# A change to a kernel

A Trainium2 kernel in raw Bass. Each change is traced through the code before it is run; then its result is given, and at the end why.

## The inputs

The reference program's inputs, by name, type and shape:

~~~text
x: float32 [4, 512, 512]
itok_BxS_13_99985: int32 [4, 512]
ctx_2048: float32 [4, 512, 512]
mask_Bx1xS2_ff0: float32 [4, 1, 512]
L0_attn_Wl: float32 [512, 640]
L0_attn_bl: float32 [640]
L0_attn_Wr: float32 [512, 640]
L0_attn_br: float32 [640]
L0_attn_conv_w: float32 [4, 1, 640]
L0_attn_conv_b: float32 [640]
L0_attn_Wa: float32 [640, 640]
L0_attn_ba: float32 [640]
L0_attn_Wi: float32 [640, 640]
L0_attn_bi: float32 [640]
L0_attn_lam: float32 [640]
L0_attn_Wo: float32 [640, 512]
L0_attn_bo: float32 [512]
L0_ffn_router_w: float32 [64, 512]
L0_ffn_router_bias: float32 [64]
L0_ffn_gate_w: float32 [64, 128, 512]
L0_ffn_up_w: float32 [64, 128, 512]
L0_ffn_down_w: float32 [64, 512, 128]
L0_ffn_sh_gate_w: float32 [2, 512, 512]
L0_ffn_sh_up_w: float32 [2, 512, 512]
L0_ffn_sh_down_w: float32 [2, 512, 512]
L1_attn_Wq: float32 [512, 512]
L1_attn_Wk: float32 [512, 512]
L1_attn_Wv: float32 [512, 512]
L1_attn_Wo: float32 [512, 512]
L1_ffn_ln1_w: float32 [512]
L1_ffn_ln2_w: float32 [512]
L1_ffn_kv_d_w: float32 [512, 128]
L1_ffn_q_d_w: float32 [512, 128]
L1_ffn_k_u_w: float32 [128, 256]
L1_ffn_v_u_w: float32 [128, 512]
L1_ffn_q_u_w: float32 [128, 256]
L1_ffn_rope_k_w: float32 [512, 256]
L1_ffn_rope_q_w: float32 [128, 256]
L1_ffn_o_w: float32 [512, 512]
L1_ffn_sh_gate: float32 [512, 256]
L1_ffn_sh_up: float32 [512, 256]
L1_ffn_sh_down: float32 [256, 512]
L1_ffn_r_gate: float32 [7, 512, 256]
L1_ffn_r_up: float32 [7, 512, 256]
L1_ffn_r_down: float32 [7, 256, 512]
L1_ffn_router_w: float32 [512, 7]
L1_ffn_router_b: float32 [7]
~~~

## The kernel

This version passes the check below. Parts that the changes do not touch are left out, as marked.

~~~python
from contextlib import ExitStack, contextmanager
import numpy as np
import concourse.bass as bass
from concourse import mybir
P = 128
B, S, D = 4, 512, 512
TOKENS = B * S
TILES = TOKENS // P
KD = D // P
HID = 640
KH = HID // P
EPS = 1e-5
# ... lines 13 to 24 left out
    def after(self, instruction):
        self.n += 1
        instruction.then_inc(self.semaphore, 1)
        self.engine.wait_ge(self.semaphore, self.n)
# ... lines 29 to 35 left out
    first = numbers[0]
    for now, following in zip(numbers, numbers[1:] + [None]):
# ... lines 38 to 57 left out
W_BYTES = 4 * 4 * KD * D
WEIGHT_ROOM = (W_BYTES + 3 * 4 * KH * HID) // 4
def next_place(nc):
    return -(-nc.sbuf_base // 32) * 32
def rglru_layer(nc, d, x1, route, place, expert_sums, ident):
    with stage_of(nc) as ctx:
        def sb(name, shape, dt=F32):
            return ctx.enter_context(nc.sbuf_tensor("A_" + name, shape, dt))
        def sb_at(offset, name, shape, dt=F32):
            return nc.alloc_sbuf_tensor_at("A_" + name, shape, dt, offset=offset).ap()
        def sb_twice(name, shape, other, other_shape, dt=F32, other_dt=F32):
            offset = next_place(nc)
            return sb(name, shape, dt), sb_at(offset, other, other_shape, other_dt)
        def sem(name):
            return stage_semaphore(nc, ctx, "A_" + name)
# ... lines 73 to 80 left out
        wo = sb("wo", [P, KH, D])
        xT, x_lo = sb_twice("xT", [P, KD, S], "x_lo", [P, KD, S], other_dt=F32R)
# ... lines 83 to 95 left out
        ps = ctx.enter_context(nc.psum_tensor("A_ps", [P, 8, 512], F32))
        E, T = EXPERTS_B, TILES
        tok, tokf, myself = sb("tok", [P, T], I32), sb("tokf", [P, T]), sb("myself", [P, T], I32)
        before, ones, count_up = sb("before", [P, P]), sb("ones", [P, P]), sb("count_up", [P, TILES_B + 1])
# ... lines 100 to 124 left out
        wl_in, wa_in, wi_in, wo_in, bo_in = (sem(n) for n in ("wl_in", "wa_in", "wi_in", "wo_in", "bo_in"))
# ... lines 126 to 622 left out
EXPERTS_B = 4
# ... lines 624 to 626 left out
def tokenid_expert_layer(nc, d, x1, x2, c_scale, c_quant, route, ident):
    with stage_of(nc) as ctx:
        def sb(name, shape, dt=F32):
            return ctx.enter_context(nc.sbuf_tensor("B_" + name, shape, dt))
        def sem(name):
            return stage_semaphore(nc, ctx, "B_" + name)
# ... lines 633 to 635 left out
        _, w_hi, w_lo, who, row, tile_expert = route
# ... lines 637 to 645 left out
        ps = ctx.enter_context(nc.psum_tensor("B_ps", [P, 8, 512], F32))
# ... lines 647 to 703 left out
        def _(act):
# ... lines 705 to 730 left out
            for n in range(TILES_B + 1):
# ... lines 732 to 739 left out
                b, part = part_of_c(n + 1)
# ... lines 741 to 744 left out
        def _(pe):
            def turn_x(n):
# ... lines 747 to 802 left out
        def _(dve):
# ... lines 804 to 843 left out
            def quantise_c(b, part):
                now = c[:, b]
# ... lines 846 to 857 left out
            for n in range(TILES_B):
# ... lines 859 to 862 left out
                b, part = part_of_c(n)
# ... lines 864 to 877 left out
KF = F_SHARED // P
# ... lines 879 to 883 left out
def moe_layer(nc, d, x2, acc, sums, ident):
# ... lines 885 to 889 left out
    def step_of(n):
        unit, i = divmod(n, 2 * KF)
# ... lines 892 to 897 left out
    with stage_of(nc) as ctx:
        def sb(name, shape, dt=F32):
            return ctx.enter_context(nc.sbuf_tensor("C_" + name, shape, dt))
        def sem(name):
            return stage_semaphore(nc, ctx, "C_" + name)
# ... lines 903 to 905 left out
        ps = ctx.enter_context(nc.psum_tensor("C_ps", [P, 8, 512], F32))
        xT = sb("xT", [P, KD, TOKENS])
# ... lines 908 to 913 left out
        before, ones = sb("before", [P, P], BF16), sb("ones", [P, P], BF16)
# ... lines 915 to 922 left out
        neg_max, total = sb("neg_max", [P, GROUP]), sb("total", [P, GROUP])
        best, best_at, at = sb("best", [P, GROUP, 8]), sb("best_at", [P, GROUP, 8], U32), sb("at", [P, K_C, GROUP])
# ... lines 925 to 936 left out
        x_turned, xT_ready, logits_ready, max_ready, exp_ready, mask_ready, place_ready, placed, address_ready = (
# ... lines 938 to 945 left out
        sums_in, summed, var_ready, rstd_ready, shift_ready, normal = (
# ... lines 947 to 950 left out
        def _(sp):
# ... lines 952 to 975 left out
            for j, tiles in enumerate(LOADS):
                if j >= RING:
                    sp.wait_ge(summed, LOADS[j - RING][-1] + 1)
# ... lines 979 to 1028 left out
        def _(act):
            def keep_xT(b):
                for k in range(KD):
                    act.wait_ge(x_turned, b * KD + k + 1)
                    nc.scalar.copy(xT[:, k, b * S:(b + 1) * S], ps[:, 4 + k % 2, :]).then_inc(xT_ready, 1)
# ... lines 1034 to 1039 left out
            def shared_gate(n):
                unit, down, i = step_of(n)
                if not down:
# ... lines 1043 to 1046 left out
                    bank = 4 * (m % 2) if side_by_side(n) else 0
                    nc.scalar.activation(th_s[m % 2][:], ps[:, bank, :], ACT.Tanh, scale=0.5).then_inc(th_s_ready, 1)
            def turned(q):
# ... lines 1050 to 1052 left out
                nc.scalar.copy(xgT[q % 2][:], ps[:, 4, :].rearrange("p (k m) -> p k m", k=KD)).then_inc(xgT_ready, 1)
# ... lines 1054 to 1098 left out
        def _(pe):
            def turn_batch(b):
                pe.wait_ge(x_in[b], 16)
                for k in range(KD):
                    if b * KD + k >= 2:
                        pe.wait_ge(xT_ready, b * KD + k - 1)
# ... lines 1105 to 1108 left out
            def logits(b):
                pe.wait_ge(xT_ready, (b + 1) * KD)
# ... lines 1111 to 1124 left out
            def shared_step(n):
                unit, down, i = step_of(n)
                g, s = divmod(unit, SHARED)
                if not down:
                    m = unit * KF + i
                    two = side_by_side(n) and n != LATE
                    bank = 4 * (m % 2) if side_by_side(n) else 0
                    if n == 0:
                        pe.wait_ge(shared_in, 32)
                    pe.wait_ge(xT_ready, B * KD)
                    f = s * F_SHARED + i * P
                    for part, used, done in ((0, gu_ready, gate_s), (1, hs_ready, up_s)):
# ... lines 1137 to 1141 left out
                        last.then_inc(done, 1)
                else:
# ... lines 1144 to 1148 left out
                    for m in range(KF):
                        pe.wait_ge(hs_ready, unit * KF + (m + 1 if i == 0 else KF))
# ... lines 1151 to 1153 left out
            def turn(q):
# ... lines 1155 to 1225 left out
        def _(dve):
# ... lines 1227 to 1289 left out
            def shared_step(n):
                unit, down, i = step_of(n)
                if not down:
                    m = unit * KF + i
                    bank = 4 * (m % 2) if side_by_side(n) else 0
                    dve.wait_ge(th_s_ready, m + 1)
                    nc.vector.scalar_tensor_tensor(out=gu_s[:], in0=th_s[m % 2][:], scalar=1.0,
                                                   in1=ps[:, bank, :], op0=ALU.add, op1=ALU.mult).then_inc(gu_ready, 1)
                    dve.wait_ge(gu_ready, m + 1)
                    dve.wait_ge(up_s, m + 1)
                    if i == 0 and unit:
                        dve.wait_ge(down_s, unit * KF)
                    nc.vector.tensor_tensor(hs[:, i, :], gu_s[:], ps[:, bank + 1, :], ALU.mult).then_inc(hs_ready, 1)
# ... lines 1303 to 1322 left out
            def sum_rows(t):
# ... lines 1324 to 1326 left out
                nc.vector.tensor_tensor(acc[:, t, :], acc[:, t, :], sums_of(t, 1), ALU.add).then_inc(summed, 1)
                dve.wait_ge(summed, t + 1)
# ... lines 1329 to 1332 left out
            def shifts(part, first, n):
                dve.wait_ge(rstd_ready, part + 1)
# ... lines 1335 to 1395 left out
            shifts(4, 14, 2)
HEADS, DK = 32, 16
Q_RUNS, K_RUNS = ((0, 0, 3), (3, 0, 2), (5, 0, 1)), ((0, 0, 3), (3, 1, 2), (5, 2, 1))
# ... lines 1399 to 1406 stand in the diff
        n, b = i + 3, (i + 3) // 4
        if n < CHUNKS and n % 4 == 0:
            jobs += [("turn_x", 4 * b + t) for t in range(4)]
        if n < CHUNKS:
            jobs.append(("project", 2 * n))
        if i % 4 == 0 and i >= 4:
            jobs += [("turn_o", i - 4 + t) for t in range(4)]
        if n < CHUNKS:
            jobs.append(("project", 2 * n + 1))
        if i % 4 >= 2 and (i + 2) // 4 < B:
            jobs += [("values", (i + 2) // 4 * 4 + i % 4 * 2 - 4 + t) for t in (0, 1)]
        if i % 4 <= 1 and i >= 4:
            jobs += [("out", (i // 4 - 1) * 4 + i % 4 * 2 + t) for t in (0, 1)]
        return jobs
    order = [job for i in range(FIRST, LAST + 1) for job in jobs_of(i)]
# ... lines 1422 to 1435 stand in the diff
        def sb(name, shape, dt=F32):
            return ctx.enter_context(nc.sbuf_tensor("D_" + name, shape, dt))
# ... lines 1438 to 1451 stand in the diff
        pv, rden = sb("pv", [P, S]), sb("rden", [P, 4, 4])
        o = sb("o", [P, 4, D])
        oT = [sb(f"oT{t}", [P, KD, P]) for t in range(4)]
# ... lines 1455 to 1462 stand in the diff
        v_in_psum, v_ready, o_turned, oT_ready, out_ready, summed, var_ready, rstd_ready, y_ready = (
            sem(n) for n in ("v_in_psum", "v_ready", "o_turned", "oT_ready", "out_ready", "summed", "var_ready", "rstd_ready",
                             "y_ready"))
        scores_ready, max_ready, max_turned, m_hi_ready, m_rest_ready, m_mid_ready, m_lo_ready = (
            sem(n) for n in ("scores_ready", "max_ready", "max_turned", "m_hi_ready", "m_rest_ready", "m_mid_ready", "m_lo_ready"))
# ... lines 1468 to 1474 stand in the diff
            def write_parts(m):
                n = m // 2
                sp.wait_ge(lo_ready, m + 1)
                if n >= 4:
                    sp.wait_ge(scoresT_ready, 2 * SLOTS * (n - 3))
# ... lines 1480 to 1499 stand in the diff
            for i in range(FIRST, LAST + 1):
                n = i + 3
                if n < CHUNKS:
                    write_parts(2 * n)
                    write_parts(2 * n + 1)
                if 0 <= i + 1 < CHUNKS:
                    stack_maxima(i + 1)
                if n < CHUNKS:
                    restack(2 * n)
                    restack(2 * n + 1)
        @block.gpsimd
# ... lines 1511 to 1518 stand in the diff
                t = n % 4
                pool.wait_ge(var_ready, n + 1)
                nc.gpsimd.tensor_tensor(rstd[:, t:t + 1], mv[:, t, 1:2], power[:], ALU.pow).then_inc(rstd_ready, 1)
            def cut(n, s):
                kb, at = s % 4, n * SLOTS + s
                for pair in (0, 1):
                    now = probs[at % 2][:, 2 * pair:2 * pair + 2, :]
                    pool.wait_ge(exp_ready, 2 * at + pair + 1)
                    last = nc.gpsimd.affine_select(now[:, :, 0:P], now[:, :, 0:P], [[0, 2], [1, P]], ALU.is_ge, 0.0, base=0, channel_multiplier=-1)
# ... lines 1528 to 1531 left out
            for i in range(FIRST, LAST + 1):
                for s in range(SLOTS):
                    if 0 <= i < CHUNKS:
                        cut(i, s)
                    for at in (2 * s, 2 * s + 1):
                        for kind, n in done(i, at, 1, "out"):
                            inverse_deviation(n)
            for kind, n in done(LAST + 1, 0, 1, "out"):
                inverse_deviation(n)
        @block.scalar
        def _(act):
# ... lines 1543 to 1549 stand in the diff
                if m >= 2:
                    act.wait_ge(parted[m % 2], m // 2 * 16)
# ... lines 1552 to 1565 stand in the diff
                nc.scalar.copy(oT[n % 4][:], ps[:, number["turn_o", n] % 2, :].rearrange("p (k m) -> p k m", k=KD)).then_inc(oT_ready, 1)
            def exponentials(n, s):
                kb, at = s % 4, n * SLOTS + s
                w = 256 if kb < 3 else 128
                for pair in (0, 1):
                    unit = 2 * at + pair
                    act.wait_ge(scoresT_ready, unit + 1)
                    if pair == 0 and at >= 2:
                        act.wait_ge(pv_in_psum, at - 1)
                    nc.scalar.activation(probs[at % 2][:, 2 * pair:2 * pair + 2, 0:w],
                                         ps[:, 4 + unit % 3, :].rearrange("p (h q) -> p h q", h=2)[:, :, 0:w],
                                         ACT.Exp, scale=1.0 / np.sqrt(DK)).then_inc(exp_ready, 1)
            def high_maxima(n):
                act.wait_ge(max_turned, n + 1)
                if n:
                    act.wait_ge(m_stacked, 48 * n)
                nc.scalar.activation(m_hi[:], ps[0:HC * 4, 2, 0:P], ACT.Copy, scale=-1.0).then_inc(m_hi_ready, 1)
# ... lines 1583 to 1589 stand in the diff
                    for at in (2 * s, 2 * s + 1):
                        for kind, n in done(i, at, 2, "project"):
# ... lines 1592 to 1598 stand in the diff
                                keep_v(n)
                            else:
                                keep_oT(n)
                        if 0 <= i + 1 < CHUNKS and at == 12:
                            high_maxima(i + 1)
                        if 0 <= i + 1 < CHUNKS and at == 13:
                            middle_maxima(i + 1)
        @block.tensor
        def _(pe):
            def fill(kind, n, k):
                j = number[kind, n]
                bank = j % 2
                b, t = divmod(n, 4)
                if j >= 2 and (k == 0 or kind.startswith("turn")):
                    before, m = order[j - 2]
                    pe.wait_ge(evicted[before], m + 1)
                if kind == "turn_x":
                    for c in range(KD):
                        last = nc.tensor.transpose(ps[:, bank, c * P:(c + 1) * P], x[b][:, t, c * P:(c + 1) * P], ident[:])
                    last.then_inc(x_turned, 1)
                elif kind == "turn_o":
                    pe.wait_ge(o_ready, 8 * (b + 1))
                    for c in range(KD):
# ... lines 1622 to 1639 stand in the diff
                        pe.wait_ge(oT_ready, n + 1)
                        pe.wait_ge(wo_in, 16)
                    last = nc.tensor.matmul(ps[:, bank, :], oT[t][:, k, :], wo[:, k, :], start=(k == 0), stop=(k == KD - 1))
# ... lines 1643 to 1651 stand in the diff
                    pe.wait_ge(max_ready, unit - 1)
                first = 0 if t else 128
                for h in (0, 1):
                    head = c * HC + u % 4 * 2 + h
                    last = nc.tensor.matmul(ps[:, 2 + u % 2, h * 256 + first:(h + 1) * 256], q_stack[0:STACK, head, t * P:(t + 1) * P],
                                            k_stack[0:STACK, head, (t - 1) * P + first:(t + 1) * P],
                                            start=True, stop=True, skip_group_check=True)
                last.then_inc(scores_ready, 1)
            def turn_maxima(n):
# ... lines 1661 to 1667 stand in the diff
                    pe.wait_ge(ones_ready, 1)
                for pair in (0, 1):
                    unit = 2 * (n * SLOTS + s) + pair
                    if unit >= 3:
                        pe.wait_ge(exp_ready, unit - 2)
                    bank = ps[:, 4 + unit % 3, :]
                    for h in (0, 1):
                        head = c * HC + 4 * g + 2 * pair + h
                        last = nc.tensor.matmul(bank[:, h * 256:h * 256 + w], k_stack[:, head, kb * P:(kb + 1) * P],
                                                q_stack[:, head, kb * P:kb * P + w], start=True, stop=True, skip_group_check=True)
                    last.then_inc(scoresT_ready, 1)
            def times_v(at):
                n, s = divmod(at, SLOTS)
                b, c, g, kb = n // 4, n % 4, s // 4, s % 4
                w = 256 if kb < 3 else 128
                pe.wait_ge(cut_ready, 2 * at + 2)
                if kb == 0:
                    pe.wait_ge(v_ready, 4 * (b + 1))
# ... lines 1686 to 1693 stand in the diff
                pe.wait_ge(pv_ready, group + 1)
                for t in range(4):
                    last = nc.tensor.transpose(ps[:, 7, t * P:(t + 1) * P], pv[:, t * P:(t + 1) * P], ident[:])
                last.then_inc(pv_turned, 1)
            for i in range(FIRST, LAST + 1):
                u = 0
                for s in range(SLOTS):
                    at = i * SLOTS + s
# ... lines 1702 to 1706 left out
                    many = MAXIMA[s] if 0 <= i + 1 < CHUNKS else 0
# ... lines 1708 to 1717 left out
                    if many > 2:
                        scores_for_max(i + 1, u + 2)
                    for piece in pieces_at[i, 2 * s + 1]:
                        fill(*piece)
                    u += many
        @block.vector
        def _(dve):
# ... lines 1725 to 1736 stand in the diff
                unit = n * 16 + u
                dve.wait_ge(scores_ready, unit + 1)
                if unit >= 2:
                    dve.wait_ge(max_ready, unit - 1)
                if u == 0 and n >= 2:
                    dve.wait_ge(max_turned, n - 1)
                for h in (0, 1):
                    head = u % 4 * 2 + h
                    now = ps[:, 2 + u % 2, h * 256 + first:(h + 1) * 256]
# ... lines 1746 to 1749 left out
            def rest_of_maxima(n):
                dve.wait_ge(m_hi_ready, n + 1)
                nc.vector.scalar_tensor_tensor(out=m_rest[:], in0=ps[0:HC * 4, 2, 0:P], scalar=-1.0, in1=m_hi[:],
                                               op0=ALU.mult, op1=ALU.subtract).then_inc(m_rest_ready, 1)
            def low_maxima(n):
                dve.wait_ge(m_mid_ready, n + 1)
                nc.vector.tensor_tensor(m_lo[:], m_rest[:], m_mid[:], ALU.subtract).then_inc(m_lo_ready, 1)
# ... lines 1757 to 1770 left out
            def add(n):
# ... lines 1772 to 1774 left out
                nc.vector.tensor_tensor(row, ps[:, number["out", n] % 2, :], row, ALU.add).then_inc(summed, 1)
                dve.wait_ge(summed, n + 1)
# ... lines 1777 to 1779 left out
            def normalise(n):
                b, t = divmod(n, 4)
                dve.wait_ge(rstd_ready, n + 1)
                row = x[b][:, t, :]
# ... lines 1784 to 1791 stand in the diff
                    if s % 4 == 1 and 4 <= slot <= CHUNKS * SLOTS + 1:
                        keep_o(slot // 4 - 1)
# ... lines 1794 to 1799 stand in the diff
                            add(n)
                        for kind, n in done(i, at, 2, "out"):
                            normalise(n)
                        if 0 <= i + 1 < CHUNKS:
# ... lines 1804 to 1818 left out
def fp8_layer(nc, d, x, amax_row, c_scale, c_quant, ident, late, first_normed, load_constants):
    with stage_of(nc) as ctx:
        def sb(name, shape, dt=F32):
            return ctx.enter_context(nc.sbuf_tensor("E_" + name, shape, dt))
        def sem(name):
            return stage_semaphore(nc, ctx, "E_" + name)
# ... lines 1825 to 1827 left out
        wq, xq = sb("wq", [P, B, KD, D], BF16), [sb(f"xq{j}", [P, 4, D], BF16) for j in (0, 1)]
# ... lines 1829 to 1835 left out
        ps = ctx.enter_context(nc.psum_tensor("E_ps", [P, 4, 512], F32))
        mask_in, w_in = (sem(n) for n in ("mask_in", "w_in"))
        amax_ready, all_ready, scale_ready, inverse_ready, ident_ready = (
            sem(n) for n in ("amax_ready", "all_ready", "scale_ready", "inverse_ready", "ident_ready"))
        scaled, xq_ready, turned_ready, xqT_ready, out_ready, masked, summed, mean_ready, squared, var_ready, rstd_ready, shift_ready, y_ready = (
            sem(n) for n in ("scaled", "xq_ready", "turned_ready", "xqT_ready", "out_ready", "masked", "summed", "mean_ready", "squared",
# ... lines 1842 to 1848 left out
        def _(sp):
            for b in range(B):
                sp.dma_start(mask[:, b, :], d["mask"][b].partition_broadcast(P)).then_inc(mask_in, 16)
            for b in range(B):
                sp.dma_start(wq[:, b].rearrange("p k n -> p (k n)"), c_quant[b]).then_inc(w_in, 16)
# ... lines 1854 to 1864 left out
        def _(act):
# ... lines 1866 to 1869 left out
            def keep_turned(b):
                for k in range(KD):
# ... lines 1872 to 1874 left out
                    nc.scalar.copy(xqT[b % 2][:, k, :], turned[:, k, 0:S]).then_inc(xqT_ready, 1)
# ... lines 1876 to 1912 left out
        def _(pe):
# ... lines 1914 to 1916 left out
            for b in range(B):
# ... lines 1918 to 1926 left out
                for t in range(4):
                    if b:
                        pe.wait_ge(summed, (b - 1) * 4 + t + 1)
# ... lines 1930 to 1934 left out
        def _(dve):
# ... lines 1936 to 1947 left out
            def quantise(b):
# ... lines 1949 to 1956 left out
                nc.vector.tensor_tensor(xq[b % 2][:].rearrange("p t n -> p (t n)"), w[:], g[:], ALU.subtract).then_inc(xq_ready, 1)
                dve.wait_ge(xq_ready, b + 1)
            def add_mask(b):
                if b == 0:
                    dve.wait_ge(mask_in, 16 * B)
                nc.vector.tensor_tensor(x[:, b * 4:b * 4 + 4, :], x[:, b * 4:b * 4 + 4, :],
                                        mask[:, b:b + 1, :].to_broadcast([P, 4, D]), ALU.add).then_inc(masked, 1)
            def add_up(b):
                dve.wait_ge(masked, b + 1)
                for i in range(4):
                    t = b * 4 + i
                    dve.wait_ge(out_ready, t + 1)
                    nc.vector.scalar_tensor_tensor(out=x[:, t, :], in0=ps[:, i, :], scalar=inverse[:], in1=x[:, t, :],
                                                   op0=ALU.mult, op1=ALU.add, accum_out=sums[:, t:t + 1]).then_inc(summed, 1)
                    dve.wait_ge(summed, t + 1)
# ... lines 1972 to 2009 left out
NH, HD, RD, LAT = 16, 32, 16, 128
# ... lines 2011 to 2016 left out
def latent_layer(nc, d, acc, amax_row, c_scale, c_quant, ident, out):
    with stage_of(nc) as ctx:
        def sb(name, shape, dt=F32):
            return ctx.enter_context(nc.sbuf_tensor("G_" + name, shape, dt))
# ... lines 2021 to 2035 left out
        with ExitStack() as constants:
            def const(name, shape, dt=F32):
                return constants.enter_context(nc.sbuf_tensor("F_" + name, shape, dt))
            def sem(name):
                return stage_semaphore(nc, constants, "F_" + name)
            turn, mask32, rope, half_rows = const("turn", [P, P]), const("mask32", [P, P]), const("rope", [P, 2, S]), const("half_rows", [P, 2])
# ... lines 2042 to 2044 left out
            w_kr, w_vu, wo = const("w_kr", [P, KD, 2, P]), const("w_vu", [P, D]), const("wo", [P, KD, D])
            router, bias = const("router", [P, KD, N_EXPERTS - 1]), const("bias", [N_EXPERTS - 1, 1])
            late = address_all[:, 0:TILES].bitcast(F32), address_all[:, TILES:2 * TILES].bitcast(F32), at_all[:, :, 0]
            ln1_in, low_in, rope_in, features_in, v_in, mask_in, wo_in, choice_in, places_in = (sem(n) for n in (
                "ln1_in", "low_in", "rope_in", "features_in", "v_in", "mask_in", "wo_in", "choice_in", "places_in"))
            def load_constants(sp):
# ... lines 2051 to 2058 left out
                sp.dma_start(mask32[:], d["causal_mask"]).then_inc(mask_in, 16)
                sp.dma_start(w_vu[:], d["lat_vu"]).then_inc(v_in, 16)
                sp.dma_start(wo[:], d["lat_o"].rearrange("(k p) n -> p k n", p=P)).then_inc(wo_in, 16)
# ... lines 2062 to 2072 left out
def latent_attention(nc, d, weights, arrivals, late, ctx, acc, hT, at_all, ident, ln2, spare, shared, places, choices, table, sums, normed):
    CHUNKS = B * GROUP
    FIRST, LAST, SLOTS = -3, CHUNKS, 6
# ... lines 2076 to 2079 left out
    WIDTH = (512, 384, 384)
    def jobs_of(i):
        def front(b):
            return [("turn_x", 4 * b + k) for k in range(KD)] + [("low", 2 * b), ("low", 2 * b + 1)]
        def features(b, half):
            n = 4 * b + 2 * half
            return [("rope", n), ("rope", n + 1), ("turn", n), ("nope", n), ("turn", n + 1), ("nope", n + 1)]
        def values(b):
            return [("values", 4 * b + t) for t in range(4)]
        def outs(b):
            return [("out", 4 * b + t) for t in range(4)]
        def choice(b):
            return [("turn_h", 4 * b + t) for t in range(4)] + [("logits", b), ("turn_z", b)]
        def gates(u, m):
            return [("gate", MF * u + m), ("up", MF * u + m)]
        def downs(u):
            return [("down", 4 * u + t) for t in range(4)]
        if i < 0:
            return (front(0), features(0, 0), values(0))[i - FIRST]
        b, k = divmod(i, GROUP)
        ahead = b + 1 < B
        if b == B:
            h = choice(b - 1)
            return gates(1, 0)[:1] + outs(b - 1) + gates(1, 0)[1:] + h[:4] + gates(1, 1) + h[4:] + downs(1) + [("count", b - 1)]
        if k == 0:
            return features(b, 1)[3:] + outs(b - 1) if b else features(0, 1)
        if k == 1:
            return (front(b + 1) if ahead else gates(0, 0)) + (choice(b - 1) if b else [])
        if not ahead:
            return gates(0, 1) + [("count", b - 1)] if k == 2 else downs(0)
        return features(b + 1, 0) + ([("count", b - 1)] if b else []) + values(b + 1) if k == 2 else features(b + 1, 1)[:3]
# ... lines 2111 to 2113 left out
        return KD if kind in ("low", "out", "logits", "gate", "up") or (kind == "rope" and n % 2) else 1
    COST = {"turn_x": 0.44, "turn_h": 0.44, "turn_z": 0.3, "count": 0.4}
    LAST_AT = {"out": 0, "gate": 4, "up": 4, "turn_h": 5, "logits": 7, "turn_z": 8, "down": 8, "count": 11}
    pieces_at, done_at, order = {}, {}, []
    for i in range(FIRST, LAST + 1):
        pieces = [(kind, n, k) for kind, n in jobs_of(i) for k in range(pieces_of(kind, n))]
        total = sum(COST.get(p[0], 0.86) for p in pieces)
        spent, room = 0.0, 0.0
        for at in range(2 * SLOTS):
            room += ROOM[at % 4] / (sum(ROOM) * SLOTS / 2)
            now = []
# ... lines 2125 to 2138 left out
    number = {job: j for j, job in enumerate(order)}
    def done(i, at, late, *kinds):
        return [(kind, n) for kind, n in done_at.get((i - FIRST) * 2 * SLOTS + at - late, []) if kind in kinds]
# ... lines 2142 to 2149 left out
    def sb(name, shape, dt=F32):
        return ctx.enter_context(nc.sbuf_tensor("F_" + name, shape, dt))
    def sem(name):
        return stage_semaphore(nc, ctx, "F_" + name)
    turn, mask32, rope, half_rows, ln1, w_kvd, w_qd, w_qn, w_qr, w_kn, w_kr, w_vu, wo, router, bias = weights
    ln1_in, low_in, rope_in, features_in, v_in, mask_in, wo_in, choice_in, places_in = arrivals
# ... lines 2156 to 2162 left out
    xT = spare[:, 4 * D:4 * D + KD * S].rearrange("p (k q) -> p k q", k=KD)
# ... lines 2164 to 2171 left out
    probs = [sb(f"probs{u}", [P, GROUP, WIDTH[u]]) for u in range(3)]
# ... lines 2173 to 2188 left out
    total = sb("total", [P, 4, 1])
    ps = ctx.enter_context(nc.psum_tensor("F_ps", [P, 8, 512], F32))
    stored, m_stacked = sem("stored"), sem("m_stacked")
# ... lines 2192 to 2197 left out
    mean_ready, rms_ready, xn_ready, x_turned, xT_ready, low_in_psum, low_ready = (sem(n) for n in (
        "mean_ready", "rms_ready", "xn_ready", "x_turned", "xT_ready", "low_in_psum", "low_ready"))
    raw_in_psum, raw_ready, plain_ready, turned_in_psum, turned_taken, full_ready, nope_in_psum, nope_ready, feature_ready = (
        sem(n) for n in ("raw_in_psum", "raw_ready", "plain_ready", "turned_in_psum", "turned_taken", "full_ready", "nope_in_psum",
                         "nope_ready", "feature_ready"))
    v_in_psum, v_ready, out_ready, summed = (sem(n) for n in ("v_in_psum", "v_ready", "out_ready", "summed"))
    scores_ready, max_ready, max_turned, m_hi_ready, m_rest_ready, m_mid_ready, m_lo_ready = (sem(n) for n in (
        "scores_ready", "max_ready", "max_turned", "m_hi_ready", "m_rest_ready", "m_mid_ready", "m_lo_ready"))
    scoresT_ready, exp_ready, cut_ready, probs_read, pv_in_psum, oT_ready = (sem(n) for n in (
        "scoresT_ready", "exp_ready", "cut_ready", "probs_read", "pv_in_psum", "oT_ready"))
    dve_step = sem("dve_step")
    evicted = {"turn_x": xT_ready, "low": low_ready, "rope": raw_ready, "turn": turned_taken, "nope": nope_ready,
# ... lines 2210 to 2244 left out
    def _(pool):
# ... lines 2246 to 2280 left out
        for b in range(1, B):
            now = slice(4 * b, 4 * b + 4)
# ... lines 2283 to 2305 left out
    def _(act):
        def bank_of(kind, n):
            return ps[:, 6 + number[kind, n] % 2, :]
        def keep_xT(n):
            act.wait_ge(x_turned, n + 1)
            k = n % 4
            nc.scalar.activation(xT[:, k, :], bank_of("turn_x", n), ACT.Copy, scale=ln1[:, k:k + 1]).then_inc(xT_ready, 1)
# ... lines 2313 to 2395 left out
    def _(pe):
        def fill(kind, n, k):
            j = number[kind, n]
            bank = ps[:, 6 + j % 2, :]
# ... lines 2400 to 2543 left out
        for i in range(FIRST, LAST + 1):
            for s in range(SLOTS):
                unit = unit_in(i, s)
# ... lines 2547 to 2559 left out
    def _(dve):
        steps = Steps(dve, dve_step)
# ... lines 2562 to 2579 left out
            nc.vector.tensor_tensor(full[n % 2][:], bank_of("turn", n), rope[:, 1, :], ALU.mult).then_inc(turned_taken, 1)
# ... lines 2581 to 2676 left out
        def place(b):
            dve.wait_ge(counted, b + 1)
            now = slice(8 * b, 8 * b + 8)
            if b == B - 1:
                nc.vector.tensor_copy(totals[:], bank_of("count", b)[:, 8 * R:9 * R])
# ... lines 2682 to 2690 left out
        for b in range(1, B):
            now = slice(4 * b, 4 * b + 4)
# ... lines 2693 to 2747 left out
    def sb(name, shape, dt=F32):
        return ctx.enter_context(nc.sbuf_tensor("G_" + name, shape, dt))
    def sem(name):
        return stage_semaphore(nc, ctx, "G_" + name)
# ... lines 2752 to 2759 left out
    ps = ctx.enter_context(nc.psum_tensor("G_ps", [P, 8, 512], F32))
# ... lines 2761 to 2796 left out
        (gathered, x_turned, xT_ready, product1, tile_th_ready, tile_hid_ready, hid_turned, hidT_ready, product2, y_ready, stored) = (
            [sem(f"{n}{j}") for j in (0, 1)] for n in ("gathered", "x_turned", "xT_done", "product1_", "tile_th_ready",
                                                       "tile_hid_ready", "hid_turned", "hidT_ready", "product2_",
                                                       "tile_y", "stored"))
# ... lines 2801 to 2811 left out
        def done(i, c):
            return i + (c // 2 + 1)
# ... lines 2814 to 3081 left out
            def keep_xT(i, c):
                a = c % 2
                dve.wait_ge(x_turned[a], done(i, c))
                dve.wait_ge(product1[a], done_before(i, c))
                nc.vector.tensor_tensor(xgT[a][:], ps[:, a, :].rearrange("p (k m) -> p k m", k=KD),
                                        ln2[:].unsqueeze(2).to_broadcast([P, KD, P]), ALU.mult).then_inc(xT_ready[a], 1)
# ... lines 3088 to 3145 left out
def program(nc, d, out):
# ... lines 3147 to 3151 left out
    with ExitStack() as held:
# ... lines 3153 to 3155 left out
        w_lo = nc.alloc_sbuf_tensor_at("B_w_lo", [P, EXPERTS_B, KD, D], F32R, offset=place).ap()
        w_hi = nc.alloc_sbuf_tensor_at("B_w_hi", [P, EXPERTS_B, KD, D], F32R, offset=place + W_BYTES).ap()
        route = [w, w_hi, w_lo] + [held.enter_context(nc.sbuf_tensor("B_" + n, shape, I32)) for n, shape in (
# ... lines 3159 to 3214 left out
    turn = np.zeros((RD, RD), np.float32)
# ... lines 3216 to 3242 left out
~~~

## The check

Each version is built for the chip and then run in the instruction-level simulator with its race detector on. The run must end, and the outputs must be finite and agree with the reference within bounds. A version can fail by a data race, a semaphore race, a deadlock, NaN or inf, wrong values, a read of memory that it has not written, or a refusal by the build. The simulator fills memory that was never written with NaN and refuses most reads of bytes that still belong to an earlier tile.

## Change 1, to the kernel above

~~~diff
--- before.py
+++ after.py
@@ -1399,8 +1399,12 @@
 STACK = 6 * DK
 CHUNKS = 4 * B
 HC = HEADS // 4
+V_ROW = HEADS * (DK + 1) + DK - 1
 def window_attention_layer(nc, d, rows, amax_row, ident):
     FIRST, LAST, SLOTS = -3, CHUNKS + 1, 8
+    RING_D = 3
+    PIECES = {"turn_x": 1, "turn_o": 1, "project": 3 * KD, "values": 3 * KD, "out": KD}
+    COST = {"turn_x": 0.44, "turn_o": 0.44, "project": 0.23, "values": 0.23, "out": 0.86}
     MAXIMA = (3, 3, 3, 3, 2, 2, 0, 0)
     def jobs_of(i):
         jobs = []
@@ -1422,14 +1426,20 @@
     number = {job: j for j, job in enumerate(order)}
     pieces_at, done_at = {}, {}
     for i in range(FIRST, LAST + 1):
-        pieces = [(kind, n, k) for kind, n in jobs_of(i) for k in range(1 if kind.startswith("turn") else KD)]
+        pieces = [(kind, n, k) for kind, n in jobs_of(i) for k in range(PIECES[kind])]
         if i == CHUNKS:
             pieces = [None] * 4 + pieces
+        costs = [COST[piece[0]] if piece else COST["out"] for piece in pieces]
+        least = 2 * SLOTS * COST["out"] if i >= CHUNKS else 0.0
+        total, spent = max(sum(costs), least), 0.0
         for at in range(2 * SLOTS):
-            many = max(len(pieces), 2 * SLOTS)
-            now = [piece for piece in pieces[at * many // (2 * SLOTS):(at + 1) * many // (2 * SLOTS)] if piece]
+            now = []
+            while pieces and (at == 2 * SLOTS - 1 or spent + costs[0] / 2 <= (at + 1) * total / (2 * SLOTS)):
+                spent += costs.pop(0)
+                now.append(pieces.pop(0))
+            now = [piece for piece in now if piece]
             pieces_at[i, at] = now
-            done_at[(i - FIRST) * 2 * SLOTS + at] = [(kind, n) for kind, n, k in now if kind.startswith("turn") or k == KD - 1]
+            done_at[(i - FIRST) * 2 * SLOTS + at] = [(kind, n) for kind, n, k in now if k == PIECES[kind] - 1]
     def done(i, at, late, *kinds):
         return [(kind, n) for kind, n in done_at.get((i - FIRST) * 2 * SLOTS + at - late, []) if kind in kinds]
     with stage_of(nc) as ctx:
@@ -1438,14 +1448,19 @@
         def sem(name):
             return stage_semaphore(nc, ctx, "D_" + name)
         mask = sb("mask", [P, 256])
-        wq, wk, wv, wo = (sb(n, [P, KD, D]) for n in ("wq", "wk", "wv", "wo"))
+        def sb_twice(name):
+            offset = next_place(nc)
+            return sb(name, [P, KD, D]), nc.alloc_sbuf_tensor_at(f"D_{name}_lo", [P, KD, D], F32R, offset=offset).ap()
+        (wq, wq_lo), (wk, wk_lo), (wv, wv_lo) = (sb_twice(n) for n in ("wq", "wk", "wv"))
+        wq_hi, wk_hi, wv_hi = (sb(n, [P, KD, D], F32R) for n in ("wq_hi", "wk_hi", "wv_hi"))
+        wo = sb("wo", [P, KD, D])
         x = [rows[:, 4 * b:4 * b + 4, :] for b in range(B)]
-        xT = sb("xT", [P, KD, S])
+        xT_hi, xT_lo = sb("xT_hi", [P, KD, S], F32R), sb("xT_lo", [P, KD, S], F32R)
         parts = [sb(f"parts{j}", [P, 3, S], BF16) for j in (0, 1)]
         hi, mid, lo = ([parts[j][:, n, :] for j, n in enumerate(o)] for o in ((0, 2), (1, 1), (2, 0)))
-        rest = [sb(f"rest{j}", [P, S]) for j in (0, 1)]
-        q_stack, k_stack = sb("q_stack", [STACK + 3, HEADS, S], BF16), sb("k_stack", [STACK + 3, HEADS, S], BF16)
-        v = [sb(f"v{j}", [P, 4, HEADS, 2 * DK]) for j in (0, 1)]
+        rest = sb("rest", [P, S])
+        q_stack, k_stack = (sb(n, [STACK + 3, RING_D * HC, S], BF16) for n in ("q_stack", "k_stack"))
+        v = [sb(f"v{j}", [P, 4, V_ROW]) for j in (0, 1)]
         maxima = [sb(f"maxima{j}", [P, HC, 4]) for j in (0, 1)]
         m_hi, m_mid, m_lo, m_rest = (sb(n, [HC * 4, P], t) for n, t in (("m_hi", BF16), ("m_mid", BF16), ("m_lo", BF16), ("m_rest", F32)))
         probs = [sb(f"probs{j}", [P, 4, 256]) for j in (0, 1)]
@@ -1455,8 +1470,11 @@
         stats, mv, rstd, power = sb("stats", [P, 6]), sb("mv", [P, 4, 2]), sb("rstd", [P, 4]), sb("power", [P, 1])
         ps = ctx.enter_context(nc.psum_tensor("D_ps", [P, 8, 512], F32))
         parts_dram = nc.dram_tensor("qk_parts", (8, 3, P, S), BF16).ap()
-        mask_in, wq_in, wk_in, wv_in, wo_in = (sem(n) for n in ("mask_in", "wq_in", "wk_in", "wv_in", "wo_in"))
-        parted, stacked, m_stacked = [sem(f"parted{j}") for j in (0, 1)], [sem(f"stacked{c}") for c in range(4)], sem("m_stacked")
+        mask_in, wk_in, wv_in, wo_in = (sem(n) for n in ("mask_in", "wk_in", "wv_in", "wo_in"))
+        wq_in = [sem(f"wq_in{k}") for k in range(KD)]
+        wq_hi_ready, wk_hi_ready, wv_hi_ready, wq_lo_ready, wk_lo_ready, wv_lo_ready, xT_lo_ready = (sem(n) for n in (
+            "wq_hi_ready", "wk_hi_ready", "wv_hi_ready", "wq_lo_ready", "wk_lo_ready", "wv_lo_ready", "xT_lo_ready"))
+        parted, stacked, m_stacked = [sem(f"parted{j}") for j in (0, 1)], [sem(f"stacked{c}") for c in range(RING_D)], sem("m_stacked")
         ones_ready, v_cleared = sem("ones_ready"), sem("v_cleared")
         x_turned, xT_ready, qk_ready, hi_ready, rest_ready, mid_ready, lo_ready = (
             sem(n) for n in ("x_turned", "xT_ready", "qk_ready", "hi_ready", "rest_ready", "mid_ready", "lo_ready"))
@@ -1468,7 +1486,9 @@
         scoresT_ready, exp_ready, cut_ready, pv_in_psum, pv_ready, pv_turned, o_ready = (
             sem(n) for n in ("scoresT_ready", "exp_ready", "cut_ready", "pv_in_psum", "pv_ready", "pv_turned", "o_ready"))
         dve_step, pool_step = sem("dve_step"), sem("pool_step")
-        evicted = {"turn_x": xT_ready, "project": rest_ready, "values": v_ready, "turn_o": oT_ready, "out": summed}
+        evicted = {"turn_x": xT_lo_ready, "project": rest_ready, "values": v_ready, "turn_o": oT_ready, "out": summed}
+        def by_head(t):
+            return t[:, :, 0:HEADS * (DK + 1)].rearrange("p t (h e) -> p t h e", h=HEADS)
         block = ctx.enter_context(nc.Block(no_gpsimd_drain=True))
         @block.sync
         def _(sp):
@@ -1480,20 +1500,23 @@
                 sp.dma_start(parts_dram[m % 8].rearrange("r p t -> p r t"), parts[m % 2][:]).then_inc(parted[m % 2], 16)
             def restack(m):
                 stack, runs = (k_stack, K_RUNS) if m % 2 else (q_stack, Q_RUNS)
-                c = m // 2 % 4
+                n, c = m // 2, m // 2 % RING_D
+                if n >= RING_D:
+                    sp.wait_ge(scoresT_ready, 2 * SLOTS * (n - RING_D + 1))
                 sp.wait_ge(parted[m % 2], (m // 2 + 1) * 16)
                 for r, part, count in runs:
                     sp.dma_start(stack[r * DK:(r + count) * DK, c * HC:(c + 1) * HC, :],
                                  parts_dram[m % 8, part:part + count].rearrange("r (e h) t -> (r e) h t", e=DK)
                                  ).then_inc(stacked[c], 16)
             def stack_maxima(n):
-                c = n % 4
+                c = n % RING_D
                 for r, (part, part_ready) in enumerate(((m_hi, m_hi_ready), (m_mid, m_mid_ready), (m_lo, m_lo_ready))):
                     sp.wait_ge(part_ready, n + 1)
                     sp.dma_start(q_stack[STACK + r:STACK + r + 1, c * HC:(c + 1) * HC, :].rearrange("o h t -> o (h t)"),
                                  part[:]).then_inc(m_stacked, 16)
-            for w, n, arrived in ((wq, "Wq", wq_in), (wk, "Wk", wk_in)):
-                sp.dma_start(w[:], d["win_" + n].rearrange("(k p) n -> p k n", p=P)).then_inc(arrived, 16)
+            for k in range(KD):
+                sp.dma_start(wq[:, k, :], d["win_Wq"][k * P:(k + 1) * P, :]).then_inc(wq_in[k], 16)
+            sp.dma_start(wk[:], d["win_Wk"].rearrange("(k p) n -> p k n", p=P)).then_inc(wk_in, 16)
             sp.dma_start(mask[:], d["window_mask"][:, 0, 0, :]).then_inc(mask_in, 16)
             for w, n, arrived in ((wv, "Wv", wv_in), (wo, "Wo", wo_in)):
                 sp.dma_start(w[:], d["win_" + n].rearrange("(k p) n -> p k n", p=P)).then_inc(arrived, 16)
@@ -1511,8 +1534,8 @@
         def _(pool):
             steps = Steps(pool, pool_step)
             for j in (0, 1):
-                steps.after(nc.gpsimd.memset(v[j][:].rearrange("p t h e -> p (t h e)"), 0.0))
-                nc.gpsimd.memset(v[j][:, :, :, DK:DK + 1], 1.0).then_inc(v_cleared, 1)
+                steps.after(nc.gpsimd.memset(v[j][:].rearrange("p t r -> p (t r)"), 0.0))
+                nc.gpsimd.memset(by_head(v[j])[:, :, :, DK:DK + 1], 1.0).then_inc(v_cleared, 1)
             steps.after(nc.gpsimd.memset(power[:], -0.5))
             nc.gpsimd.memset(k_stack[STACK:STACK + 3, :, :], 1.0).then_inc(ones_ready, 1)
             def inverse_deviation(n):
@@ -1543,7 +1566,7 @@
             def keep_xT(n):
                 act.wait_ge(x_turned, n + 1)
                 t = n % 4
-                nc.scalar.copy(xT[:, :, t * P:(t + 1) * P],
+                nc.scalar.copy(xT_hi[:, :, t * P:(t + 1) * P],
                                ps[:, number["turn_x", n] % 2, :].rearrange("p (k m) -> p k m", k=KD)).then_inc(xT_ready, 1)
             def high(m):
                 act.wait_ge(qk_ready, m + 1)
@@ -1552,14 +1575,14 @@
                 nc.scalar.copy(hi[m % 2][:], ps[:, number["project", m] % 2, :]).then_inc(hi_ready, 1)
             def middle(m):
                 act.wait_ge(rest_ready, m + 1)
-                nc.scalar.copy(mid[m % 2][:], rest[m % 2][:]).then_inc(mid_ready, 1)
+                nc.scalar.copy(mid[m % 2][:], rest[:]).then_inc(mid_ready, 1)
             def keep_v(n):
                 b, t = divmod(n, 4)
                 act.wait_ge(v_in_psum, n + 1)
                 act.wait_ge(v_cleared, b % 2 + 1)
                 if b >= 2:
                     act.wait_ge(pv_in_psum, 4 * SLOTS * (b - 1))
-                nc.scalar.copy(v[b % 2][:, t, :, 0:DK],
+                nc.scalar.copy(by_head(v[b % 2])[:, t, :, 0:DK],
                                ps[:, number["values", n] % 2, :].rearrange("p (h e) -> p h e", h=HEADS)).then_inc(v_ready, 1)
             def keep_oT(n):
                 act.wait_ge(o_turned, n + 1)
@@ -1583,7 +1606,17 @@
             def middle_maxima(n):
                 act.wait_ge(m_rest_ready, n + 1)
                 nc.scalar.copy(m_mid[:], m_rest[:]).then_inc(m_mid_ready, 1)
+            def high_of(w_hi, w, arrived, w_hi_ready):
+                act.wait_ge(arrived, 16)
+                nc.scalar.copy(w_hi, w).then_inc(w_hi_ready, 1)
+            for n in range(4):
+                keep_xT(n)
+            for k in range(KD):
+                high_of(wq_hi[:, k, :], wq[:, k, :], wq_in[k], wq_hi_ready)
+            high_of(wk_hi[:], wk[:], wk_in, wk_hi_ready)
             for i in range(FIRST, LAST + 1):
+                if i == FIRST + 1:
+                    high_of(wv_hi[:], wv[:], wv_in, wv_hi_ready)
                 for s in range(SLOTS):
                     if 0 <= i < CHUNKS:
                         exponentials(i, s)
@@ -1592,7 +1625,8 @@
                             middle(n)
                         for kind, n in done(i, at, 0, "turn_x", "project", "values", "turn_o"):
                             if kind == "turn_x":
-                                keep_xT(n)
+                                if n >= 4:
+                                    keep_xT(n)
                             elif kind == "project":
                                 high(n)
                             elif kind == "values":
@@ -1622,18 +1656,32 @@
                         last = nc.tensor.transpose(ps[:, bank, c * P:(c + 1) * P], o[:, t, c * P:(c + 1) * P], ident[:])
                     last.then_inc(o_turned, 1)
                 elif kind == "project":
-                    w, c = (wk if n % 2 else wq), n // 2 % 4
+                    w_hi, w_lo, c = (wk_hi, wk_lo, n // 2 % 4) if n % 2 else (wq_hi, wq_lo, n // 2 % 4)
+                    part, q = divmod(k, KD)
                     if k == 0:
                         pe.wait_ge(xT_ready, 4 * (n // 8 + 1))
-                        pe.wait_ge(wk_in if n % 2 else wq_in, 16)
-                    last = nc.tensor.matmul(ps[:, bank, :], w[:, k, c * P:(c + 1) * P], xT[:, k, :], start=(k == 0), stop=(k == KD - 1))
-                    if k == KD - 1:
+                    if k < KD:
+                        pe.wait_ge(wk_hi_ready if n % 2 else wq_hi_ready, 1 if n % 2 else k + 1)
+                    if k == KD:
+                        pe.wait_ge(xT_lo_ready, 4 * (n // 8 + 1))
+                    if k == 2 * KD:
+                        pe.wait_ge(wk_lo_ready if n % 2 else wq_lo_ready, 1)
+                    last = nc.tensor.matmul(ps[:, bank, :], (w_lo if part == 2 else w_hi)[:, q, c * P:(c + 1) * P],
+                                            (xT_lo if part == 1 else xT_hi)[:, q, :], start=(k == 0), stop=(k == 3 * KD - 1))
+                    if k == 3 * KD - 1:
                         last.then_inc(qk_ready, 1)
                 elif kind == "values":
+                    part, q = divmod(k, KD)
                     if k == 0:
-                        pe.wait_ge(wv_in, 16)
-                    last = nc.tensor.matmul(ps[:, bank, :], xT[:, k, t * P:(t + 1) * P], wv[:, k, :], start=(k == 0), stop=(k == KD - 1))
-                    if k == KD - 1:
+                        pe.wait_ge(xT_ready, 4 * (b + 1))
+                        pe.wait_ge(wv_hi_ready, 1)
+                    if k == KD:
+                        pe.wait_ge(xT_lo_ready, 4 * (b + 1))
+                    if k == 2 * KD:
+                        pe.wait_ge(wv_lo_ready, 1)
+                    last = nc.tensor.matmul(ps[:, bank, :], (xT_lo if part == 1 else xT_hi)[:, q, t * P:(t + 1) * P],
+                                            (wv_lo if part == 2 else wv_hi)[:, q, :], start=(k == 0), stop=(k == 3 * KD - 1))
+                    if k == 3 * KD - 1:
                         last.then_inc(v_in_psum, 1)
                 else:
                     if k == 0:
@@ -1643,9 +1691,9 @@
                     if k == KD - 1:
                         last.then_inc(out_ready, 1)
             def scores_for_max(n, u):
-                t, c, unit = u // 4, n % 4, n * 16 + u
+                t, c, unit = u // 4, n % RING_D, n * 16 + u
                 if u == 0:
-                    pe.wait_ge(stacked[c], 16 * 6 * (n // 4 + 1))
+                    pe.wait_ge(stacked[c], 16 * 6 * (n // RING_D + 1))
                     if n:
                         pe.wait_ge(m_rest_ready, n)
                 if unit >= 2:
@@ -1661,7 +1709,7 @@
                 pe.wait_ge(max_ready, 16 * (n + 1))
                 nc.tensor.transpose(ps[0:HC * 4, 2, 0:P], maxima[n % 2][:].rearrange("p h t -> p (h t)"), ident[:]).then_inc(max_turned, 1)
             def scores_for_exp(n, s):
-                g, kb, c = s // 4, s % 4, n % 4
+                g, kb, c = s // 4, s % 4, n % RING_D
                 w = 256 if kb < 3 else 128
                 if s == 0:
                     pe.wait_ge(m_stacked, 48 * (n + 1))
@@ -1686,8 +1734,9 @@
                     if at:
                         pe.wait_ge(o_ready, at // 4)
                 for h in range(4):
+                    first = (c * HC + 4 * g + h) * (DK + 1)
                     last = nc.tensor.matmul(ps[h * (P // 4):(h + 1) * (P // 4), 7, kb * P:kb * P + w],
-                                            v[b % 2][:, kb, c * HC + 4 * g + h, :], probs[at % 2][:, h, 0:w], start=(kb == 0), stop=True,
+                                            v[b % 2][:, kb, first:first + 2 * DK], probs[at % 2][:, h, 0:w], start=(kb == 0), stop=True,
                                             skip_group_check=True)
                 last.then_inc(pv_in_psum, 1)
             def turn_pv(group):
@@ -1725,12 +1774,12 @@
             steps = Steps(dve, dve_step)
             def split(m):
                 dve.wait_ge(hi_ready, m + 1)
-                if m >= 2:
-                    dve.wait_ge(mid_ready, m - 1)
-                nc.vector.tensor_tensor(rest[m % 2][:], ps[:, number["project", m] % 2, :], hi[m % 2][:], ALU.subtract).then_inc(rest_ready, 1)
+                if m >= 1:
+                    dve.wait_ge(lo_ready, m)
+                nc.vector.tensor_tensor(rest[:], ps[:, number["project", m] % 2, :], hi[m % 2][:], ALU.subtract).then_inc(rest_ready, 1)
             def low(m):
                 dve.wait_ge(mid_ready, m + 1)
-                nc.vector.tensor_tensor(lo[m % 2][:], rest[m % 2][:], mid[m % 2][:], ALU.subtract).then_inc(lo_ready, 1)
+                nc.vector.tensor_tensor(lo[m % 2][:], rest[:], mid[m % 2][:], ALU.subtract).then_inc(lo_ready, 1)
             def maximum(n, u):
                 t = u // 4
                 first = 0 if t else 128
@@ -1784,8 +1833,23 @@
                 nc.vector.tensor_scalar(row, row, mv[:, t, 0:1], rstd[:, t:t + 1], ALU.subtract, ALU.mult).then_inc(y_ready, 1)
                 dve.wait_ge(y_ready, n + 1)
                 nc.vector.tensor_reduce(amax_row[:, n:n + 1], row, AX_X, ALU.max, apply_absolute_value=True)
+            def low_xT(n):
+                dve.wait_ge(xT_ready, n + 1)
+                t = n % 4
+                now = slice(t * P, (t + 1) * P)
+                nc.vector.tensor_tensor(xT_lo[:, :, now], ps[:, number["turn_x", n] % 2, :].rearrange("p (k m) -> p k m", k=KD),
+                                        xT_hi[:, :, now].bitcast(F32), ALU.subtract).then_inc(xT_lo_ready, 1)
+            def low_of(w_lo, w, w_hi, w_hi_ready, count, w_lo_ready):
+                dve.wait_ge(w_hi_ready, count)
+                nc.vector.tensor_tensor(w_lo, w[:], w_hi[:].bitcast(F32), ALU.subtract).then_inc(w_lo_ready, 1)
+            for n in range(4):
+                low_xT(n)
+            low_of(wq_lo, wq, wq_hi, wq_hi_ready, KD, wq_lo_ready)
+            low_of(wk_lo, wk, wk_hi, wk_hi_ready, 1, wk_lo_ready)
             dve.wait_ge(mask_in, 16)
             for i in range(FIRST, LAST + 1):
+                if i == FIRST + 1:
+                    low_of(wv_lo, wv, wv_hi, wv_hi_ready, 1, wv_lo_ready)
                 u = 0
                 for s in range(SLOTS):
                     slot = i * SLOTS + s
@@ -1794,6 +1858,9 @@
                     for at in (2 * s, 2 * s + 1):
                         for kind, n in done(i, at, 1, "project"):
                             split(n)
+                        for kind, n in done(i, at, 0, "turn_x"):
+                            if n >= 4:
+                                low_xT(n)
                         for kind, n in done(i, at, 3, "project"):
                             low(n)
                         for kind, n in done(i, at, 0, "out"):
~~~

### Trace

1. The hunks, in order.
- V_ROW = 559, RING_D = 3, and the PIECES and COST tables are new.
- Pieces are placed over the 16 positions of an iteration by cost. `done_at` uses the last piece.
- Weights: `wq/wk/wv` each get an F32R alias `_lo` on the same bytes and a separate F32R `_hi`. `xT` becomes `xT_hi` and `xT_lo`. `rest` is single. The stacks hold 3 chunks, and `v` rows are packed at 17 per head.
- Semaphores: `wq_in` is a list of 4, the hi/lo ready semaphores and `xT_lo_ready` are new, and `stacked` has 3. `evicted["turn_x"]` becomes `xT_lo_ready`.
- SP: `restack` waits on `scoresT_ready`, and the wq load is in four DMAs.
- Pool: the memsets use the new v layout.
- ACT: `keep_xT`, `high_of`, a prologue, and wv at FIRST+1.
- PE: `project` and `values` take 12 matmuls, stack indices are modulo 3, and the v slice is new.
- DVE: `split` waits on `lo_ready`; `low_xT`, `low_of` and a prologue are new.

2. Does the space still fit? Old bytes per partition for the changed tensors: four weights 32768, xT 8192, rest 4096, stacks 65536, v 32768, together 143360. New: weights and `_hi` 49152, wo 8192, xT pair 16384, rest 2048, stacks 2·24·512·2 = 49152, v 2·4·559·4 = 17888, together 142816. These tensors shrink by 544 bytes together, so a space refusal is not indicated.

3. Is the aliasing of `wq_lo` on `wq` ordered? `high_of` on ACT waits for the DMA (16), copies, and increments `wq_hi_ready` four times. DVE waits for 4, then runs `tensor_tensor(w_lo, w[:], w_hi[:].bitcast(F32))`, an elementwise write in place. PE reads `_lo` only after `wq_lo_ready >= 1`. wk and wv have the same chain with count 1. Both operands of each new matmul are F32R, and ACT or DVE writes them under an F32R name.

4. Do `keep_xT` and `low_xT` share a bank unordered? DVE waits `xT_ready >= n+1`, so ACT has finished that bank. ACT's next turn is in the other bank, and PE refills only after `xT_lo_ready`. The overwrite for batch b falls in i = 4b-3. Projects of batch b-1 end in i = 4b-4 and its values in i = 4b-5. `x_turned` comes from a later PE instruction, and the Trainium skill (TensorE page) says that matmuls complete in program order. No race follows.

5. Does the packed `v` reach past the row? Head 31 starts at 527, and 527+32 = 559 = V_ROW. The last 15 elements stay zero. Rows 17 to 31 of every head's output but head 31's now hold finite products with the next head's values instead of zeros. The lines that pick from `pv` are left out. Head index `c * HC` in `times_v` keeps c = n % 4, which is the real head.

6. Is the ring of 3 protected? `restack` for chunk n waits for 16·(n-2), which is all exp scores of chunk n-3, the last reader of slot n % 3. `stacked[c]` gets 6 DMAs per chunk, and PE waits 96·(n//3+1). `stack_maxima(n)` comes two SP iterations after that restack, so its rows are protected too.

7. `split(m)` now waits `lo_ready >= m`, and DVE itself runs `low(m-1)`. Can `split(m)` come first? Split runs one position after completion, low three positions after, and split precedes low within a position, so consecutive completions need a distance of at least 3. The completion positions are:
- i=-3: total 7.28, 0.455 per position. Project 0 last piece at 4.405/0.455 = 9.68, position 9; project 1 at 7.165/0.455 = 15.75, position 15.
- i=-2, -1: 0.69 per position, giving 3.83 and 7.83, positions 3 and 7.
- i=0: only projects 6 and 7, total 5.52, 0.345 per position, positions 7 and 15.
- i=1: as i=-3, positions 9 and 15. i=2: positions 3 and 7.
- i=4: 0.885 per position, giving 2.99 and 8.10, positions 2 and 8. i=5: positions 4 and 8.
- i=12, the last: positions 2 and 8.

The smallest distance is 4 (for example 15 to 16+3), so `low(m-1)` is always ahead. This self-wait is safe.

8. Those positions raise another question: at i=0, project 7 used to finish at position 7 (8 pieces, many = 16). It now finishes at position 15. Check: after 23 pieces spent is 5.29, plus 0.115 is 5.405, and 15·0.345 = 5.175 is smaller, so only the last position takes it. What follows project 7?
- ACT `high(7)` at (0,15).
- DVE `split(7)` at (1,0).
- ACT `middle(7)` from `done(i, at, 2, "project")`: key 48+15 = 63 = 64+1-2, so (1,1).
- DVE `low(7)` at (1,2).

SP at i=0, n=3 runs `write_parts(6)`, `write_parts(7)`, then `stack_maxima(1)`. `write_parts(7)` holds at `sp.wait_ge(lo_ready, m + 1)`, value 8.

9. Does anything before `middle(7)` need `stack_maxima(1)`? ACT in iteration 1, slot 0 begins with `exponentials(i, s)`, printed ahead of the `for at` loop. For n=1, s=0: at = 8, unit = 16, so it waits `scoresT_ready >= 17`. Sixteen increments come from chunk 0; the 17th is from `scores_for_exp(1, 0)`, which waits `m_stacked >= 48 * (n + 1)` = 96. `stack_maxima(0)` supplies 48; the other 48 come only from `stack_maxima(1)`. The cycle is:
- ACT in `exponentials(1,0)` waits for PE.
- PE waits for `m_stacked` 96.
- SP has not issued `stack_maxima(1)`: it waits for `lo_ready` 8.
- `low(7)` on DVE waits `mid_ready >= 8`.
- `middle(7)` stands on ACT behind `exponentials(1,0)`.

Each engine's waits hold its own stream in order, so nothing goes around this. PE's call order in left-out lines does not matter: the 17th increment needs 96 wherever the call stands.

10. Was the cycle open before? Project 7 completed at (0,7), `middle(7)` ran at (0,9), and `low(7)` at (0,10), all inside iteration 0. In the new version i=1 would meet the same shape with project 9. At i=-3 the late completion is harmless, because exponentials start at i=0. i=-1 completes project 5 at position 7, so `stack_maxima(0)` goes out.

11. Does the prologue stop earlier? PE needs turns 0 to 3; ACT and DVE serve all four before the weights. SP issues every weight load before any wait. At i=-2, `high_of` for wv needs only `wv_in`, and DVE then follows. The run reaches chunk 0.

12. Weighing: aliasing, ring, v packing and the single `rest` hold on the printed lines. The four-engine cycle after chunk 0 depends on no timing and is met on every schedule, with no earlier fault found. The forecast is a hang with ACT at `exponentials(1, 0)`, PE at `m_stacked`, SP at `lo_ready`, and DVE unable to finish `low(7)`.

Verdict before the run: it deadlocks (chance of passing: 4 in 100).

### Result

The version deadlocked.

~~~text
DeadlockException: Deadlock detected!
simulate(): machine quiescent with 18 timeline(s) still parked — deadlock:
  core 0 I-11177: parked on SemWait { wait: SyncWait { sync_type: semaphore, id: 139, ant_name: Some("D_m_stacked"), wait_mode: sem_ge_imm, wait_value: Some(96), wait_reg: None }, receive_overhead_ns: 12 }
  core 0 I-14620: parked on SemWait { wait: SyncWait { sync_type: semaphore, id: 135, ant_name: Some("D_xT_ready"), wait_mode: sem_ge_imm, wait_value: Some(5), wait_reg: None }, receive_overhead_ns: 7 }
  core 0 I-8687: parked on SemWait { wait: SyncWait { sync_type: semaphore, id: 130, ant_name: Some("D_lo_ready"), wait_mode: sem_ge_imm, wait_value: Some(8), wait_reg: None }, receive_overhead_ns: 0 }
  core 0 I-9036: parked on SemWait { wait: SyncWait { sync_type: semaphore, id: 112, ant_name: Some("D_exp_ready"), wait_mode: sem_ge_imm, wait_value: Some(17), wait_reg: None }, receive_overhead_ns: 35 }
[cut]
~~~

## Trying a fix

Step 9 found this cycle: `D_m_stacked` 96 is PE, `D_lo_ready` 8 is SP in `write_parts(7)`, `D_exp_ready` 17 is Pool in `cut(1, 0)`. `D_xT_ready` 5 adds DVE in `low_xT(4)`, ahead of `low(7)`. SP must issue `stack_maxima(1)` before that wait.

~~~diff
--- before.py
+++ after.py
@@ -1523,9 +1523,9 @@
             for i in range(FIRST, LAST + 1):
                 n = i + 3
+                if 0 <= i + 1 < CHUNKS:
+                    stack_maxima(i + 1)
                 if n < CHUNKS:
                     write_parts(2 * n)
                     write_parts(2 * n + 1)
-                if 0 <= i + 1 < CHUNKS:
-                    stack_maxima(i + 1)
                 if n < CHUNKS:
                     restack(2 * n)
~~~

`stack_maxima(i + 1)` needs only maxima made in iteration i, so 96 arrives and ACT reaches `middle(7)`. The same order covers project 9. The delayed `write_parts` is needed first by `high` in iteration i+1, and `restack` still precedes its maxima by two iterations. Counts and space stay the same. The risk is a fault hidden after chunk 0: the left-out DVE placement of maxima beside `low_xT`, or the packed rows of `pv`. Chance of passing: 84 in 100.

The patched version passed the check.

The run confirms that the cycle is gone; the patched version was not run on a chip. The patch cures the fault. It gives up an overlap: where the next chunk has maxima, both `write_parts` calls now wait for them, and ACT makes their high part only at position 12. The patch orders more than it needs: `stack_maxima` between the two writes would also come before the wait in `write_parts(7)`. Pool's wait is a bystander: it waits for ACT, and the cycle closes without it.

## Why change 1 failed

The rule comes from the code: in-order streams whose waits form a cycle. The passing kernel had the same SP order and exponentials, but it spread project 7's pieces so that `low(7)` ran at (0,10), ahead of iteration 1's first exponentials. A chip would hang too (not run); the Trainium skill's hang page names unsatisfiable semaphore waits as a cause.

The trace in hindsight. The forecast was right. Steps 8 and 9 decided it, and their position arithmetic holds.

Step 9 is false in one link: "`low(7)` on DVE waits `mid_ready >= 8`". DVE never gets there. `turn_x` 4 ends at (1,0), since 0.22 <= 0.455, so `low_xT(4)` precedes `low(7)`. The cycle closes either way, through ACT.

The result settles that the prologue runs through and that the run reaches the end of chunk 0. The patched version's pass, with the order of two SP blocks changed, supports the closings on space, aliasing, ring and single `rest`. Step 5 left the `pv` reading to left-out lines; the pass supports it as well.

To carry over. When a change redistributes work over schedule positions, recompute the finishing positions in every iteration (here both i=0, the lightest, and i=1 finish at position 15), and check that the follow-up steps, delayed by fixed offsets, still precede the next iteration's first wait that depends on them, also through another engine's in-order queue.
